# Start-up of the GRU scan: zeroing the PSUM gate banks, projecting the first two blocks, and seeding the first steps on chip

A Trainium2 kernel in Tile, reviewed for correctness before it was run.

## The reference

~~~python
import numpy as np
import jax
import jax.numpy as jnp
def _softmax(x, axis=-1):
    return jax.nn.softmax(x, axis=axis)
def _gelu(x):
    return jax.nn.gelu(x, approximate=True)
def _silu(x):
    return jax.nn.silu(x)
def _sigmoid(x):
    return jax.nn.sigmoid(x)
def _layernorm(x, axis=-1, eps=1e-05):
    m = jnp.mean(x, axis=axis, keepdims=True)
    v = jnp.var(x, axis=axis, keepdims=True)
    return (x - m) / jnp.sqrt(v + eps)
def _scatter_add(tgt, idx, src, axis=0):
    return tgt.at[idx].add(src)
def _segment_sum(src, seg, n):
    return jax.ops.segment_sum(src, seg, n)
kernel_name = 'mk_adaln_ffn_d1_seqx_r4_c4f3bc'
def setup_inputs(seed: int=0):
    np.random.seed(seed)
    _w = jnp.asarray
    def _rec_inputs():
        import jax
        import jax.numpy as jnp
        _rk = jax.random.key(seed)
        x = -1.394e-06 + 0.9999 * jax.random.normal(jax.random.fold_in(_rk, 1), (8, 256, 512), jnp.float32)
        _lenS = 256 - jax.random.randint(jax.random.fold_in(_rk, 7), (8,), 0, max(1, 256 // 4) + 1, jnp.int32)
        _lenS2 = 256 - jax.random.randint(jax.random.fold_in(_rk, 8), (8,), 0, max(1, 256 // 4) + 1, jnp.int32)
        cond_2048 = -0.00499425 + 1.0058 * jax.random.normal(jax.random.fold_in(_rk, 11), (8, 512), jnp.float32)
        return (x, cond_2048)
    x, cond_2048 = _rec_inputs()
    def _L0_cond_setup():
        import jax, jax.numpy as jnp
        import numpy as np
        B, T, D = (16, 128, 512)
        key = jax.random.key(seed)
        k0, k1, k2, k3 = jax.random.split(key, 4)
        scale = 1.0 / np.sqrt(D)
        return {'initial_state': jax.random.normal(k0, (B, D), jnp.float32), 'inputs': jax.random.normal(k1, (B, T, D), jnp.float32), 'W_ih': jax.random.normal(k2, (D, 3 * D), jnp.float32) * scale, 'W_hh': jax.random.normal(k3, (D, 3 * D), jnp.float32) * scale, 'b_ih': jnp.zeros((3 * D,), jnp.float32), 'b_hh': jnp.zeros((3 * D,), jnp.float32)}
    _L0_cond_all = _L0_cond_setup()
    _L0_cond_in = {k: v for k, v in _L0_cond_all.items() if k in ('W_ih', 'W_hh', 'b_ih', 'b_hh')}
    del _L0_cond_all
    def _L0_ffn_setup():
        import jax, jax.numpy as jnp
        import numpy as np
        H = 512
        E = 8
        TOPK = 2
        I_MOE = 256
        I_SH = 1024
        def _silu_and_mul(gu):
            g, u = jnp.split(gu, 2, axis=-1)
            return jax.nn.silu(g) * u
        key = jax.random.key(seed)
        ks = jax.random.split(key, 6)
        s = lambda *sh: 1.0 / np.sqrt(sh[-2])
        hidden_states = jax.random.normal(ks[0], (2, 256, H), dtype=jnp.float32)
        w_gate = jax.random.normal(ks[1], (H, E), dtype=jnp.float32) * (1.0 / np.sqrt(H))
        w_gate_up = jax.random.normal(ks[2], (E, H, 2 * I_MOE), dtype=jnp.float32) * (1.0 / np.sqrt(H))
        w_down = jax.random.normal(ks[3], (E, I_MOE, H), dtype=jnp.float32) * (1.0 / np.sqrt(I_MOE))
        w_sh_gate_up = jax.random.normal(ks[4], (H, 2 * I_SH), dtype=jnp.float32) * (1.0 / np.sqrt(H))
        w_sh_down = jax.random.normal(ks[5], (I_SH, H), dtype=jnp.float32) * (1.0 / np.sqrt(I_SH))
        return {'hidden_states': hidden_states, 'w_gate': w_gate, 'w_gate_up': w_gate_up, 'w_down': w_down, 'w_sh_gate_up': w_sh_gate_up, 'w_sh_down': w_sh_down}
    _L0_ffn_all = _L0_ffn_setup()
    _L0_ffn_in = {k: v for k, v in _L0_ffn_all.items() if k in ('w_gate', 'w_gate_up', 'w_down', 'w_sh_gate_up', 'w_sh_down')}
    del _L0_ffn_all
    return {'x': x, 'cond_2048': cond_2048, 'L0_cond_W_ih': _L0_cond_in['W_ih'], 'L0_cond_W_hh': _L0_cond_in['W_hh'], 'L0_cond_b_ih': _L0_cond_in['b_ih'], 'L0_cond_b_hh': _L0_cond_in['b_hh'], 'L0_ffn_w_gate': _L0_ffn_in['w_gate'], 'L0_ffn_w_gate_up': _L0_ffn_in['w_gate_up'], 'L0_ffn_w_down': _L0_ffn_in['w_down'], 'L0_ffn_w_sh_gate_up': _L0_ffn_in['w_sh_gate_up'], 'L0_ffn_w_sh_down': _L0_ffn_in['w_sh_down']}
def reference(x, cond_2048, L0_cond_W_ih, L0_cond_W_hh, L0_cond_b_ih, L0_cond_b_hh, L0_ffn_w_gate, L0_ffn_w_gate_up, L0_ffn_w_down, L0_ffn_w_sh_gate_up, L0_ffn_w_sh_down):
    import jax
    import jax.numpy as jnp
    def _L0_cond_ref(initial_state, inputs, W_ih, W_hh, b_ih, b_hh):
        import jax, jax.numpy as jnp
        import numpy as np
        B, T, D = (16, 128, 512)
        def cell(h, x):
            gi = x @ W_ih + b_ih
            gh = h @ W_hh + b_hh
            i_r, i_z, i_n = jnp.split(gi, 3, axis=-1)
            h_r, h_z, h_n = jnp.split(gh, 3, axis=-1)
            r = jax.nn.sigmoid(i_r + h_r)
            z = jax.nn.sigmoid(i_z + h_z)
            n = jnp.tanh(i_n + r * h_n)
            h_new = (1.0 - z) * n + z * h
            return (h_new, h_new)
        xs = jnp.swapaxes(inputs, 0, 1)
        _, hs = jax.lax.scan(cell, initial_state, xs)
        return jnp.swapaxes(hs, 0, 1)
    def _L0_ffn_ref(hidden_states, w_gate, w_gate_up, w_down, w_sh_gate_up, w_sh_down):
        import jax, jax.numpy as jnp
        import numpy as np
        H = 512
        E = 8
        TOPK = 2
        I_MOE = 256
        I_SH = 1024
        def _silu_and_mul(gu):
            g, u = jnp.split(gu, 2, axis=-1)
            return jax.nn.silu(g) * u
        orig_shape = hidden_states.shape
        x = hidden_states.reshape(-1, orig_shape[-1])
        router_logits = x @ w_gate
        probs = jax.nn.softmax(router_logits, axis=-1)
        topk_w, topk_ids = jax.lax.top_k(probs, TOPK)
        topk_w = topk_w / jnp.sum(topk_w, axis=-1, keepdims=True)
        combine = jnp.sum(topk_w[..., None] * jax.nn.one_hot(topk_ids, E, dtype=x.dtype), axis=1)
        gu = jnp.einsum('th,ehf->etf', x, w_gate_up)
        act = _silu_and_mul(gu)
        eo = jnp.einsum('eti,eih->eth', act, w_down)
        routed = jnp.einsum('te,eth->th', combine, eo)
        shared = _silu_and_mul(x @ w_sh_gate_up) @ w_sh_down
        return (routed + shared).reshape(orig_shape)
    x = x + _L0_ffn_ref(_L0_cond_ref(cond_2048, x, L0_cond_W_ih, L0_cond_W_hh, L0_cond_b_ih, L0_cond_b_hh), L0_ffn_w_gate, L0_ffn_w_gate_up, L0_ffn_w_down, L0_ffn_w_sh_gate_up, L0_ffn_w_sh_down)
    return x
_drawn_inputs = setup_inputs
def setup_inputs(seed=0):
    import zlib
    import numpy as np
    out = dict(_drawn_inputs(seed))
    spreads = {'L0_cond_b_ih': (0.0, 0.1), 'L0_cond_b_hh': (0.0, 0.339)}
    factors = {}
    for name, (base, spread) in spreads.items():
        noise = np.random.default_rng([zlib.crc32(name.encode()), seed]).standard_normal(out[name].shape)
        drawn = base * np.exp(spread * noise) if base else spread * noise
        out[name] = jnp.asarray(drawn.astype(out[name].dtype))
    for name, factor in factors.items():
        out[name] = (out[name] * factor).astype(out[name].dtype)
    return out
~~~

## The kernel before

This version passed the check below.

Parts that the change does not touch are left out, as marked.

~~~python
from collections import deque
from contextlib import ExitStack
import concourse.bass as bass
import concourse.tile as tile
from concourse import mybir
from concourse.masks import make_identity, make_upper_triangular
from concourse._compat import with_exitstack
F32 = mybir.dt.float32
BF16 = mybir.dt.bfloat16
I32 = mybir.dt.int32
AF = mybir.ActivationFunctionType
ALU = mybir.AluOpType
AX = mybir.AxisListType
PSUM = bass.MemoryType.PSUM
P = 128
TS = 16
SC = 4
NS = 2
NH = 4
@with_exitstack
def kernel_body(
    ctx: ExitStack,
    tc: tile.TileContext,
    x: bass.AP,
    h0: bass.AP,
    w_ih: bass.AP,
    w_hh: bass.AP,
    b_ih: bass.AP,
# ... lines 29 to 35 left out
):
    nc = tc.nc
    B, T, D = x.shape
    G3 = w_ih.shape[1]
    E = w_gate.shape[1]
    IM = w_down.shape[1]
    ISH = w_sh_down.shape[0]
    NQ = D // P
    NB = T // TS
    NSH = ISH // IM
    NF = IM // P
    assert B * TS == P and D == 512 and G3 == 3 * D and IM == 256 and ISH % IM == 0
    NTOK = B * T
    NT = (2 * NTOK - E) // P + E
    NM = NTOK // P
    NW = NQ + NF
    assert NT <= P and E * NW == 2 * 2 * 3 * NQ
    const = ctx.enter_context(tc.tile_pool(name="const", bufs=1))
    wts = ctx.enter_context(tc.tile_pool(name="wts", bufs=1))
    xpool = ctx.enter_context(tc.tile_pool(name="xpool", bufs=3))
    state = ctx.enter_context(tc.tile_pool(name="state", bufs=1))
    two = ctx.enter_context(tc.tile_pool(name="two", bufs=2))
    three = ctx.enter_context(tc.tile_pool(name="three", bufs=3))
    dram = ctx.enter_context(tc.tile_pool(name="dram", bufs=1, space=bass.MemoryType.DRAM))
    ps_gru = ctx.enter_context(tc.tile_pool(name="ps_gru", bufs=1, space=PSUM))
    ps_mm = ctx.enter_context(tc.tile_pool(name="ps_mm", bufs=3, space=PSUM))
    ps_o = ctx.enter_context(tc.tile_pool(name="ps_o", bufs=2, space=PSUM))
    ctx.enter_context(tc.manual_schedule())
    x_tiles = {}
    NG = 4
    turns = [(j, c, slice(32 * j + TS * c, 32 * j + TS * (c + 1))) for j in range(4) for c in range(2)]
    def load_x(k):
        xt = xpool.tile([P, NG, P], F32, tag="x", name=f"x_{k}")
        v = x.rearrange("(g c) t (j m) -> j c t g m", c=2, j=4)
        for j, c, ps in turns:
            nc.sync.dma_start(xt[ps], v[j, c, k * TS : (k + 1) * TS])
        x_tiles[k] = xt
    def load_x_plain(k):
        xt = xpool.tile([P, D], F32, tag="x", name=f"x_{k}")
        src = x[:, k * TS : (k + 1) * TS, :]
        nc.sync.dma_start(xt, src if k else src.rearrange("b t d -> t b d"))
        x_tiles[k] = xt
    we = wts.tile([P, E, NW, D], F32, name="we")
    wih = we[:, E - 2 : E].rearrange("p e w n -> p (e w n)").rearrange("p (q n) -> p q n", q=NQ)
    whh = we[:, E - 4 : E - 2].rearrange("p e w n -> p (e w n)").rearrange("p (q n) -> p q n", q=NQ)
    bias = const.tile([P, G3], F32, name="bias")
    bias_h = we[:, 0, 0:2].rearrange("p w n -> p (w n)")
    load_x_plain(0)
    for q in range(NQ):
        if q == NQ - 1:
            nc.sync.dma_start(bias, b_ih.partition_broadcast(P))
            nc.sync.dma_start(bias_h, b_hh[0 : 2 * D].partition_broadcast(P))
        nc.sync.dma_start(wih[:, q], w_ih.rearrange("(p q) n -> q p n", q=NQ)[q])
    load_x_plain(1)
    w_hh_v = w_hh.rearrange("(q p) n -> p q n", p=P)
    for g in (0, 2, 1):
        cols = slice(g * D, (g + 1) * D)
        nc.sync.dma_start(whh[:, :, cols], w_hh_v[:, :, cols])
    load_x(2)
    h = we[:, 0, 3, 0:P].rearrange("p (q i) -> p q i", q=NQ)
    nc.vector.memset(h, 0.0)
    h0v = h0.rearrange("b (q j i) -> b j q i", q=NQ, j=4)
    for j in range(4):
        nc.scalar.dma_start(h[32 * j : 32 * j + B], h0v[:, j])
    nc.scalar.activation(const.tile([P, 1], F32, name="warm"), h[:, 0, B : B + 1], AF.Sigmoid)
    wg = wts.tile([P, NQ, 32], F32, name="wg")
    nc.vector.memset(wg, 0.0)
    wsu = [wts.tile([P, NQ, 2, IM], F32, name=f"wsu_{c}") for c in range(NSH)]
    wsd = [wts.tile([P, NF, D], F32, name=f"wsd_{c}") for c in range(NSH)]
    loads = deque()
    def load(*parts):
        def issue():
            for tile_, src in parts:
                nc.gpsimd.dma_start(tile_, src)
        loads.append(issue)
    def load_shared():
        load((wg[:, :, 0:E], w_gate.rearrange("(q p) e -> p q e", p=P)))
        up = w_sh_gate_up.rearrange("d (two c f) -> two c d f", two=2, f=IM)
        down = w_sh_down.rearrange("(c f p) n -> c p f n", p=P, f=NF)
        for c in range(NSH):
            for two_i in range(2):
                src = up[two_i, c].rearrange("(q p) f -> p q f", p=P)
                for qs in (slice(0, NQ // 2), slice(NQ // 2, NQ)):
                    load((wsu[c][:, qs, two_i, :], src[:, qs]))
            for f in range(NF):
                load((wsd[c][:, f, :], down[c][:, f, :]))
    def load_up(e):
        for q in range(NQ):
            load((we[:, e, q, :], w_gate_up[e, q * P : (q + 1) * P, :]))
    def load_down(e):
        for f in range(NF):
            load((we[:, e, NQ + f, :], w_down[e, f * P : (f + 1) * P, :]))
    def load_expert(e):
        load_up(e)
        load_down(e)
    seeds = [const.tile([P, SC, 2 * P], F32, name=f"seeds_{i}") for i in range(NS)]
    seeds_n = [const.tile([P, SC, P], F32, name=f"seeds_n_{i}") for i in range(NS)]
    seed_hn = we[:, 0, 2, 0:P]
    states = [const.tile([P, NQ, 32], F32, name=f"hT_{i}") for i in range(NH)]
    nc.vector.memset(seeds[0], 0.0)
    ident = const.tile([P, P], F32, name="ident")
    make_identity(nc, ident)
    banks = {g: ps_gru.tile([P, D], F32, name=f"ps_{g}") for g in ("rn", "z", "x")}
    for bank in banks.values():
        nc.tensor.matmul(
            bank[:, 0 : 2 * P], seeds[0][:, 0, 0:P], seeds[0][:, 0], start=True, stop=True
        )
    gate_of = {"r": banks["rn"][:, 0:P], "n": banks["rn"][:, P : 2 * P], "z": banks["z"][:, 0:P]}
    xT_of = {}
    def turn_x_plain(k):
        ps = ps_o.tile([P, NQ, P], F32, tag="po", name=f"xTp_{k}")
        xt = x_tiles.pop(k)
        for q in range(NQ):
            nc.tensor.transpose(ps[:, q, :], xt.rearrange("p (m q) -> p q m", q=NQ)[:, q], ident)
        xT_of[k] = two.tile([P, NG, NQ, 32], F32, tag="xrT", name=f"xT_{k}")
        nc.vector.tensor_copy(
            xT_of[k].rearrange("p g q s -> p q g s"), ps.rearrange("p q (g s) -> p q g s", g=NG)
        )
    turn_x_plain(0)
    for st in [seed_hn, *seeds[1:], *states]:
        nc.vector.memset(st, 0.0)
    tri = const.tile([P, P], BF16, name="tri")
    make_upper_triangular(nc, tri, val=1.0, diag=False)
    ones = const.tile([P, P], BF16, name="ones")
    nc.gpsimd.memset(ones, 1.0)
    before = const.tile([P, E, E], F32, name="before")
    upto = const.tile([P, E, E], F32, name="upto")
    nc.gpsimd.memset(before, 0.0)
    nc.gpsimd.memset(upto, 0.0)
    for e in range(E):
        if e:
            nc.gpsimd.memset(before[:, e, 0:e], 1.0)
        nc.gpsimd.memset(upto[:, e, 0 : e + 1], 1.0)
    blank = const.tile([P, P], F32, name="blank")
    nc.gpsimd.memset(blank, 0.0)
    counted = deque(range(0, D, 2 * NM))
    def counting(name, n, base, step, channel):
        at = counted.popleft()
        i = we[:, 1, 3, at : at + n].bitcast(I32)
        nc.gpsimd.iota(i, [[step, n]], base=base, channel_multiplier=channel)
        f = const.tile([P, n], F32, name=name)
        nc.vector.tensor_copy(f, i)
        return f
    part = counting("part", 1, 0, 0, 1)
    first_place = counting("first_place", E, 0, NTOK, 0)
    full = counting("full", NM, 0, P, 0)
# ... lines 182 to 184 left out
    seq_i = const.tile([P, 1], I32, name="seq_i")
    nc.gpsimd.iota(seq_i, [[0, 1]], base=0, channel_multiplier=1)
    nc.vector.tensor_scalar(seq_i, seq_i, TS.bit_length() - 1, None, ALU.arith_shift_right)
    nc.vector.tensor_scalar(seq_i, seq_i, T - TS, None, ALU.mult)
    nc.vector.tensor_tensor(row_of, row_of, seq_i, ALU.add)
    said_0 = const.tile([P, E, 2], F32, name="said_0")
    said = [const.tile([P, 2, 2], F32, name=f"said_{i}") for i in range(1, 3)]
    sel = const.tile([P, E], F32, name="sel")
    nc.vector.tensor_reduce(
        sel, ident.rearrange("p (q x) -> p x q", q=4)[:, 0:E, :], AX.X, ALU.add
    )
    gi_later = const.tile([P, 4, 3, P], F32, name="gi")
    gi_first = we[:, 2, 0:3].rearrange("p w n -> p (w n)").rearrange("p (j g n) -> p j g n", j=4, g=3)
    gi_first_dram = [
        dram.tile([TS // SC, 4, SC, B, (2 - i) * P], F32, name=f"gid_{'rz' if i == 0 else 'n'}_first")
        for i in (1, 0)
    ]
    gi_dram = [
        [
            dram.tile([4, B, TS, P], F32, name=f"gid_n_{i}"),
            dram.tile([4, B, TS, 2 * P], F32, name=f"gid_rz_{i}"),
        ]
        for i in range(1, NB)
    ]
    gi_dram.insert(0, None)
    b_hn = b_hh[2 * D : G3].rearrange("(q j i) -> j q i", q=NQ, j=4)
    for j in range(4):
        nc.gpsimd.dma_start(
            seed_hn[32 * j : 32 * j + B].rearrange("b (q i) -> b q i", q=NQ),
            b_hn[j].partition_broadcast(B),
        )
    for tile_ in seeds_n:
        nc.gpsimd.tensor_copy(tile_, seed_hn.unsqueeze(1).broadcast_to([P, SC, P]))
    rows = dram.tile([B, T, D], F32, name="rows")
    listed = dram.tile([E * NM + 1, P, 2], F32, name="listed")
    dealt = dram.tile([E * NM + 1, P, D], F32, name="dealt")
    vacant = we[:, 1, 0].rearrange("p (l v) -> p l v", v=2)[:, 0:P]
    lanes = we[:, 1, 1, 0:P].bitcast(I32)
    nc.gpsimd.iota(lanes, [[T, B], [1, TS]], base=0, channel_multiplier=0)
    nc.vector.memset(vacant[:, :, 1], 0.0)
    nc.vector.tensor_copy(vacant[:, :, 0], lanes)
    nothing = we[:, 1, 2]
    nc.gpsimd.memset(nothing, 0.0)
    load((listed[0:P], vacant), (listed[P : E * NM + 1], vacant[0 : E * NM + 1 - P]))
    load((dealt[E * NM], nothing))
    spare = deque()
    def for_transposes(shape, name):
        spare.rotate(-1)
        n = shape[0] * (shape[1] if len(shape) > 1 else 1)
        bank = spare[0][:, 0:n]
        return bank if len(shape) == 1 else bank.rearrange("p (a b) -> p a b", b=shape[1])
    turned_x = {}
    def transpose_x(k):
        xT = two.tile([P, NG, NQ, 32], F32, tag="xrT", name=f"xT_{k}")
        nc.vector.transpose(
            xT.rearrange("p g q s -> p (g q s)"), x_tiles.pop(k).rearrange("p g (i q) -> p g q i", q=NQ)
        )
        xT_of[k] = xT
        if k + 1 < NB:
            load_x(k + 1)
    def multiply(ps, lhs, rhs, start, stop):
        for c in range(4):
            nc.tensor.matmul(
                ps[32 * c : 32 * c + 32],
                lhs(c),
                rhs,
                start=start,
                stop=stop,
                skip_group_check=True,
            )
    def columns(t_):
        return lambda c: t_[:, 32 * c : 32 * c + 32]
    WINDOW = 1.1
    PER_STEP = 2 * NQ
    afterwards = deque()
    class Piece:
        def __init__(self, issue, end=None, parts=NQ, cost=1, size=P):
            self.issue, self.end, self.parts, self.cost, self.size = issue, end, parts, cost, size
            self.done = 0
        def left(self):
            return (self.parts - self.done) * self.cost
        def run(self, room):
            a, b = self.done, self.parts
            if room is not None:
                b = min(b, a + int(room / self.cost))
            if b > a or self.parts == 0:
                self.issue(slice(a * self.size, b * self.size))
            self.done = b
            if b == self.parts and self.end is not None:
                self.end()
            return (b - a) * self.cost
    def matmul_piece(issue, end=None):
        return Piece(issue, end)
    def afterward(cost, work):
        item = [cost, work]
        afterwards.append(item)
        def needed():
            while item in afterwards:
                afterwards.popleft()[1]()
        return needed
    held = deque(maxlen=3)
    def bank_of(shape, name):
# ... lines 287 to 291 left out
        return ps_mm.tile(shape, F32, tag="mm", name=name), readers
    def catch_up(room):
        while afterwards and (room is None or afterwards[0][0] <= room):
            cost, work = afterwards.popleft()
            work()
            if room is not None:
                room -= cost
    def project(k, g):
        box = {}
        def issue(q, cols):
            if q == 0 and cols.start == 0:
                if k in turned_x:
                    turned_x.pop(k)()
                box["ps"], _ = bank_of([P, D], f"gip_{k}_{g}")
            multiply(
                box["ps"][:, cols],
                lambda c: xT_of[k][:, c, q, :],
                wih[:, q, g * D + cols.start : g * D + cols.stop],
                start=(q == 0 and cols.start == 0),
                stop=(q == NQ - 1 and cols.stop == D),
            )
        def by_group(t_):
            return t_.rearrange("p (q j i) -> p j q i", q=NQ, j=4)
        def end():
            gi = gi_later if k else gi_first
            to_gi = gi[:, :, g, :].rearrange("p j (q i) -> p j q i", q=NQ)
            bias_g = by_group(bias[:, g * D : (g + 1) * D])
            if k == 0:
                nc.vector.tensor_tensor(to_gi, by_group(box["ps"]), bias_g, ALU.add)
            else:
                nc.scalar.copy(to_gi, by_group(box["ps"]))
                nc.gpsimd.tensor_tensor(to_gi, to_gi, bias_g, ALU.add)
            if g > 0:
                projected.add((k, "rzn"[g]))
            if g > 0 and k == 0:
                send_first(g, 0)
            elif g > 0:
                to = gi_dram[k][g % 2].rearrange("j b t n -> (b t) j n")
                if g == 1:
                    nc.sync.dma_start(to.rearrange("p j (a n) -> p j a n", a=2), gi[:, :, 0:2, :])
                else:
                    nc.sync.dma_start(to, gi[:, :, 2, :])
        return [
            matmul_piece(lambda cols, q=q: issue(q, cols), end if q == NQ - 1 else None)
            for q in range(NQ)
        ]
    projected = set()
    def send_first(g, c):
        rows_ = slice(SC * B * c, SC * B * (c + 1))
        to = gi_first_dram[g % 2][c].rearrange("j t b n -> (t b) j n")
        if g == 1:
            nc.scalar.dma_start(to.rearrange("p j (a n) -> p j a n", a=2), gi_first[rows_, :, 0:2, :])
        else:
            nc.scalar.dma_start(to, gi_first[rows_, :, 2, :])
    def load_seeds(c, of="nz"):
        k, o = divmod(c * SC, TS)
        steps = slice(o, o + SC)
        for g in of:
            assert (k, g) in projected
            tile_, at_row = (seeds_n[c % NS], B) if g == "n" else (seeds[c % NS], 0)
            for j in range(4):
                if k:
                    src = gi_dram[k][int(g != "n")][j, :, steps, :]
                else:
                    src = gi_first_dram[int(g != "n")][o // SC, j].rearrange("t b n -> b t n")
                by = nc.sync if c else nc.scalar if g == "z" else nc.gpsimd
                row = 32 * j + at_row
                by.dma_start(tile_[row : row + B], src)
    def open_gate(n, g):
        if n >= T:
            return
        c, t = divmod(n, SC)
        if g == "n":
            src = seeds_n[c % NS][:, t]
        else:
            src = seeds[c % NS][:, t].rearrange("p (a n) -> p a n", a=2)[:, "rz".index(g)]
        nc.scalar.copy(gate_of[g], src)
    whh_v = whh.rearrange("p q (a k j i) -> p q j a k i", a=3, k=NQ, j=4)
    hc_of = {}
    def new_hc(m):
        if m % 3 == 2:
            return we[:, 3, NQ:NW].rearrange("p w n -> p (w n)").rearrange(
                "p (g q s) -> p g q s", g=2 * NG, q=NQ
            )
        return two.tile([P, 2 * NG, NQ, 32], F32, tag="hc", name=f"hc_{m}")
    def hc_of_block(k):
        return hc_of[k // 2][:, NG * (k % 2) : NG * (k % 2) + NG]
    turned_gates = {g: state.tile([P, NQ, 32], F32, name=f"{g}T") for g in "rnz"}
    hn = state.tile([P, NQ, B], F32, name="hn")
    last_hn = state.tile([P, 1], F32, name="last_hn")
    def step(n):
        k, t = divmod(n, TS)
        c, ts = divmod(n, SC)
        hT, new = states[n % NH], states[(n + 1) % NH][:, :, 0:B]
        for g, gates in (("rn", slice(0, 3, 2)), ("z", slice(1, 2))):
            n_ = len(g)
            for q in range(NQ):
                for j in range(4):
                    nc.tensor.matmul(
                        banks[g][32 * j : 32 * j + B, 0 : n_ * P].rearrange(
                            "b (a k i) -> b a k i", a=n_, k=NQ
                        ),
                        hT[:, q, 0:B],
                        whh_v[:, q, j, gates],
                        start=False,
                        stop=(q == NQ - 1),
                        skip_group_check=True,
                    )
        def turned(g):
            gT = turned_gates[g]
            nc.vector.transpose(gT.rearrange("p a b -> p (a b)"), gate_of[g])
            return gT
        r, nT = turned("r")[:, :, 0:B], turned("n")
        nc.scalar.activation(r, r, AF.Sigmoid)
        open_gate(n + 1, "r")
        open_gate(n + 1, "n")
        nc.vector.tensor_tensor(r, nT[:, :, 0:B], r, ALU.mult)
        nc.vector.tensor_tensor(r, nT[:, :, B : 2 * B], r, ALU.add)
        nn = r
        nc.scalar.activation(nn, nn, AF.Tanh)
# ... lines 412 to 414 left out
        nc.vector.tensor_tensor(hn, hT[:, :, 0:B], nn, ALU.subtract)
        nc.gpsimd.tensor_copy(last_hn, hn[:, 0, 0:1])
        nc.vector.tensor_tensor(z, z, hn, ALU.mult)
        nc.vector.tensor_tensor(new, nn, z, ALU.add)
        if t == 0 and k % 2 == 0:
            hc_of[k // 2] = new_hc(k // 2)
        nc.scalar.copy(
            hc_of_block(k).rearrange("p g q (c t) -> p q g c t", t=TS)[:, :, :, :, t],
            new.rearrange("p q (g c) -> p q g c", c=2),
        )
    lg_of, rank_of, any_of, places_of, chosen, weight_of = {}, {}, {}, {}, {}, {}
    rows_at, rows_of = {}, {}
    count = const.tile([P, E], BF16, name="count")
    def choose(k):
        hc = hc_of_block(k)
        ps = bank_of([P, P + E], f"lgp_{k}")[0]
        for q in range(NQ):
            nc.tensor.matmul(
                ps[32 * q : 32 * q + 32, 0:P], wg[:, q, :], hc[:, :, q, :], start=True, stop=True
            )
        parts = two.tile([P, P], F32, tag="parts", name=f"parts_{k}", bufs=1)
        nc.scalar.copy(parts, ps[:, 0:P])
        lg_of[k] = ps, parts
    def sum_logits(k):
        ps, parts = lg_of[k]
        multiply(ps[:, P : P + E], columns(parts), sel, start=True, stop=True)
        lg = two.tile([P, E], F32, tag="lg", name=f"lg_{k}")
        nc.scalar.copy(lg, ps[:, P : P + E])
        lg_of[k] = lg
    def order_experts(k):
        lg = lg_of[k]
        of_j = lg.unsqueeze(1).broadcast_to([P, E, E])
        of_e = lg.unsqueeze(2).broadcast_to([P, E, E])
        gt = two.tile([P, E, E], F32, tag="gt", name=f"gt_{k}", bufs=1)
        eq = two.tile([P, E, E], F32, tag="eq", name=f"eq_{k}", bufs=1)
# ... lines 450 to 453 left out
        rank = two.tile([P, E], F32, tag="rank", name=f"rank_{k}")
        nc.vector.tensor_reduce(rank, gt, AX.X, ALU.add)
        rank_of[k] = rank
    def weigh(k):
        lg, rank = lg_of.pop(k), rank_of.pop(k)
        ch = two.tile([P, 2, E], F32, tag="ch", name=f"ch_{k}")
        for i in range(2):
            nc.vector.tensor_scalar(ch[:, i, :], rank, float(i), None, ALU.is_equal)
        any_ = two.tile([P, E], BF16, tag="any", name=f"any_{k}")
        nc.vector.tensor_tensor(any_, ch[:, 0, :], ch[:, 1, :], ALU.add)
        any_of[k] = any_
        gap8 = two.tile([P, E], F32, tag="gap8", name=f"gap8_{k}")
        nc.vector.tensor_tensor(gap8, ch[:, 0, :], ch[:, 1, :], ALU.subtract)
        nc.vector.tensor_tensor(gap8, gap8, lg, ALU.mult)
        gap = two.tile([P, 1], F32, tag="gap", name=f"gap_{k}")
        nc.vector.tensor_reduce(gap, gap8, AX.X, ALU.add)
        w2 = two.tile([P, 2], F32, tag="w2", name=f"w2_{k}")
# ... lines 471 to 489 left out
    def give_places(k):
        any_, ps = any_of.pop(k), places_of.pop(k)
        place = two.tile([P, E], F32, tag="place", name=f"place_{k}")
# ... lines 493 to 495 left out
        plf = two.tile([P, 2], F32, tag="plf", name=f"plf_{k}")
        nc.vector.tensor_reduce(plf, ch, AX.X, ALU.add)
        pl = two.tile([P, 2], I32, tag="pl", name=f"pl_{k}")
        nc.vector.tensor_copy(pl, plf)
        rows_at[k] = places_of[k] = pl
        if k == 0:
            last = two.tile([P, E], F32, tag="last", name="last", bufs=1)
            nc.vector.tensor_scalar(last, any_, ahead, behind, ALU.mult, ALU.add)
            places_of[k] = two.tile([P, E], I32, tag="pl_0", name="pl_0", bufs=1)
# ... lines 505 to 520 left out
    def send_rows(k):
        hr = two.tile([P, NG, P], F32, tag="y", name=f"hr_{k}")
# ... lines 523 to 528 left out
    def read_rows(k):
        rows_of[k] = two.tile([P, D], F32, tag="y", name=f"rb_{k}")
        nc.sync.dma_start(rows_of[k], rows[:, k * TS : (k + 1) * TS, :])
    def deal(tile_, at):
        nc.gpsimd.indirect_dma_start(
            out=dealt.rearrange("r p d -> (r p) d"),
# ... lines 535 to 541 left out
    def small(shape, tag, dtype=F32):
        return two.tile([P, *shape], dtype, tag=tag, name=tag, bufs=1)
# ... lines 544 to 609 left out
    def unit(name, box, lhs, w_up, w_down_, done, before_, apart=False):
# ... lines 611 to 616 left out
        def up_apart(first_q, half):
# ... lines 618 to 626 left out
            if half == 0:
                box["act"] = three.tile([P, IM], F32, tag="act", name=f"act_{name}")
                nc.scalar.activation(box["act"], box[key], AF.Sigmoid)
            nc.vector.tensor_tensor(box["act"], box[key], box["act"], ALU.mult)
        def up_end():
            box["act"] = three.tile([P, IM], F32, tag="act", name=f"act_{name}")
            gated(box["ps"], box["act"])
        def turn():
# ... lines 635 to 637 left out
            actT = two.tile([P, NF, P], F32, tag="again", name=f"actT_{name}")
# ... lines 639 to 651 left out
    def load_again(k):
        again[k] = two.tile([P, D], F32, tag="again", name=f"again_{k}")
        nc.sync.dma_start(again[k], x[:, k * TS : (k + 1) * TS, :])
    def shared_unit(m, u, n):
        c, f = divmod(u, NF)
        box = {}
        def up(two_i, qs):
# ... lines 659 to 671 left out
            if two_i == 1 and qs[-1] == NQ - 1:
                act = three.tile([P, 2 * P], F32, tag="act", name=f"act_s{u}_{m}")
# ... lines 674 to 680 left out
        def down(b, cols):
            k = 2 * m + b
            box["gated"]()
            if u == 0 and cols.start == 0:
                if k - 2 in summed:
                    summed.pop(k - 2)()
                po_of[k] = ps_o.tile([P, D], F32, tag="po", name=f"po_{k}")
# ... lines 688 to 705 left out
    def fetch_rows(i):
        if i < NT:
            xr_of[i] = xpool.tile([P, NG, P], F32, tag="x", name=f"xr_{i}")
# ... lines 709 to 713 left out
            )
            src = dealt[bass.ds(at, 1)].rearrange("o (g t) (j m) -> j t (o g) m", g=NG, j=4)
            for j in range(4):
                nc.sync.dma_start(xr_of[i][32 * j : 32 * j + 32], src[j])
    def tile_unit(i):
        box = {}
        apart = i == always - 1
        def before_():
            xrT = two.tile([P, NQ, P], F32, tag="xrT", name=f"xrT_{i}")
            nc.vector.transpose(
                xrT.rearrange("p q t -> p (q t)"),
                xr_of.pop(i).rearrange("p g (q i) -> p q g i", q=NQ),
            )
            box["xrT"] = xrT
            if i + 2 not in (always, always + 1):
                fetch_rows(i + 2)
        def weights(w):
            if "e" not in box:
# ... lines 732 to 736 left out
                )
            return we[:, bass.ds(box["e"], 1), w, :].rearrange("p o n -> p (o n)")
        def done(f, lhs, rhs):
            if apart and f < NF - 1:
                box["first"] = (lhs, rhs)
                return
            if apart:
                y = two.tile([P, D], F32, tag="y", name=f"y_{i}")
                for half in range(2):
                    cols = slice(half * IM, (half + 1) * IM)
                    ps = bank_of([P, IM], f"yp{half}_{i}")[0]
                    for n, (l, r) in enumerate((box["first"], (lhs, rhs))):
                        nc.tensor.matmul(ps, l, r[:, cols], start=(n == 0), stop=(n == NF - 1))
                    nc.vector.tensor_scalar(
                        y[:, cols], ps, laid["share"][:, i : i + 1], None, ALU.mult
                    )
            else:
                if f == 0:
                    box["y"] = bank_of([P, D], f"yp_{i}")[0]
                nc.tensor.matmul(box["y"], lhs, rhs, start=(f == 0), stop=(f == NF - 1))
                if f == NF - 1:
                    y = two.tile([P, D], F32, tag="y", name=f"y_{i}")
# ... lines 759 to 761 left out
            if f == NF - 1:
                seen = two.tile([P, 1], F32, tag="seen", name=f"seen_{i}")
                nc.gpsimd.tensor_copy(seen, y[:, D - 1 : D])
                nc.gpsimd.indirect_dma_start(
                    out=out.rearrange("b t d -> (b t) d"),
                    out_offset=bass.IndirectOffsetOnAxis(
                        ap=laid["row"][:, i : i + 1], axis=0
                    ),
                    in_=y,
                    in_offset=None,
                    compute_op=ALU.add,
                )
        return unit(
            f"t{i}",
            box,
            lambda q: box["xrT"][:, q, :],
            lambda q: weights(q),
            lambda f: weights(NQ + f),
            done,
            before_,
# ... lines 782 to 787 left out
    def feed_shared(m, u):
# ... lines 789 to 791 left out
        if len(down_later) > 2:
            queue.extend(down_later.popleft())
    def run_tile(stages):
        last, oldest = under_way["up"], under_way["turn"]
        ups = last[1] if last else []
        for work in [
            *(stages[0] if stages else []),
            *ups[: NQ // 2],
            *(oldest[2] if oldest else []),
            *ups[NQ // 2 : NQ - 1],
            *(oldest[3] if oldest else []),
            *ups[NQ - 1 :],
        ]:
            work()
        under_way.update(up=stages, turn=last)
    nc.vector.transpose(states[0].rearrange("p q b -> p (q b)"), h.rearrange("p q i -> p (q i)"))
    nc.vector.tensor_tensor(bias[:, 0 : 2 * D], bias[:, 0 : 2 * D], bias_h, ALU.add)
    first = [project(0, g) for g in range(3)]
    for q in range(NQ):
        for g in range(3):
            first[g][q].run(None)
    catch_up(None)
    load_seeds(0, "z")
    load_seeds(0, "n")
    load_shared()
    projections = deque()
    for k in range(1, NB):
        for g in range(3):
            projections.extend(project(k, g))
            if g == 0 and k + 1 < NB:
                projections.append(
                    Piece(lambda _: None, lambda k=k: turn_x_afterwards(k + 1), parts=0)
                )
    def turn_x_afterwards(k):
        turned_x[k] = afterward(1.1, lambda: transpose_x(k))
    turn_x_plain(1)
    ahead_of_it = 2 * NQ + 2
    while ahead_of_it:
        piece = projections.popleft()
        ahead_of_it -= piece.parts > 0
        piece.run(None)
    for g in gate_of:
        open_gate(0, g)
    for c in range(1, TS // SC):
        for g in (1, 2):
            send_first(g, c)
    load_seeds(1)
    due = spent = 0.0
    to_enter = deque()
    for k in range(NB):
        at = {}
        def when(t, cost, busy, work):
            at.setdefault(t, []).append((cost, busy, work))
        if k > 0:
            steps_ = (
# ... lines 847 to 850 left out
            for t, f, cost, busy in steps_:
                when(t + late, cost, busy, lambda f=f, k=k: f(k - 1))
            if k == 1:
                when(6, 0, 0.7, lambda k=k: weigh_all(k - 1))
            for i in range(2 if k > 1 else E):
                to_enter.append((k * TS + 8 + 2 * i, lambda k=k, i=i: enter(k - 1, i)))
            for i in range(2):
                when(12 + late + 2 * i, 0, 0, lambda k=k, i=i: deal_rows(k - 1, i))
        for e in range(E):
            when(2 + e, 0, 0, lambda k=k, e=e: nc.sync.dma_start(
                dealt[e * NM + k].rearrange("p (a n) -> p a n", n=P),
                blank.unsqueeze(1).broadcast_to([P, D // P, P]),
            ))
        if k > 1 and k % 2:
            for b in (3, 2):
                when(6, 0, 0, lambda k=k, b=b: load_again(k - b))
        if k == 2:
            for e in range(3):
                load_expert(e)
            load_up(3)
        if k == NB - 1:
            load_down(3)
            for e in (E - 2, E - 1):
                load_expert(e)
        quota = 33 * NQ if k < 2 else sum(p.left() for p in projections) / max(1, NB - 1 - k)
        while projections and quota > 0:
            quota -= projections[0].left()
            queue.append(projections.popleft())
        assert k == NB - 1 or len(projections) <= 13 * (NB - 2 - k), "the next block's are made"
        if k > 1:
            half = NSH * NF // 2
            for u in range(half):
                feed_shared(k // 2 - 1, half * (k % 2) + u)
        for t in range(TS):
            n = k * TS + t
            step(n)
            if (n + 1) % SC == 0 and n + 1 < T and (n + 1) // SC + NS - 1 < T // SC:
                load_seeds((n + 1) // SC + NS - 1)
            room = WINDOW
            for cost, busy, work in at.get(t, ()):
                work()
                spent += cost
                room -= busy
            if to_enter and to_enter[0][0] == n:
                to_enter.popleft()[1]()
            catch_up(room)
            if loads and (k < 2 or k == NB - 1 or t % 2):
                loads.popleft()()
            due += PER_STEP
            while queue and (queue[0].left() == 0 or due - spent >= queue[0].cost):
                spent += queue[0].run(due - spent)
                if queue[0].left() == 0:
                    queue.popleft()
            if not queue:
                spent = due
    assert not to_enter
    catch_up(None)
    spare.extend(banks.values())
    k = NB - 1
    assert not loads
    for e in (E - 4, E - 3):
        load_expert(e)
    MM = NQ
    behind_them = (8 + len(queue)) * MM
    routing = [
        (2 * MM, choose), (3 * MM, sum_logits), (4 * MM, order_experts), (4 * MM, weigh),
        (6 * MM, count_places), (6 * MM, give_places), (6 * MM, lambda k: enter(k, 0)), (6 * MM, lambda k: enter(k, 1)), (7 * MM, send_rows),
        (9 * MM, lambda k: lay_tiles(0)), (10 * MM, read_rows),
        (12 * MM, lambda k: deal_rows(k, 0)), (12 * MM, lambda k: deal_rows(k, 1)), (behind_them, lambda k: load_again(k - 1)),
        (behind_them, load_again), (15 * MM, lambda k: lay_tiles(1)),
        (22 * MM, lambda k: lay_tiles(2)), (26 * MM, lambda k: nc.gpsimd.drain()),
        (22 * MM, lambda k: fetch_rows(0)), (22 * MM, lambda k: fetch_rows(1)),
    ]
    while down_later:
        queue.extend(down_later.popleft())
    for u in range(NSH * NF):
        feed_shared(k // 2, u)
    while down_later:
        queue.extend(down_later.popleft())
    spent = 0.0
    while queue or routing:
        while routing and (spent >= routing[0][0] or not queue):
            routing.pop(0)[1](k)
        if queue:
            if len(queue) == 4:
                begun = [tile_unit(i) for i in range(2)]
                for stages in begun:
                    stages[0].pop()()
            queue.popleft().run(None)
            spent += MM
            catch_up(None)
        if loads:
            loads.popleft()()
    assert not loads
    tiles = nc.values_load(laid["steer"][0:1, NT : NT + 1], min_val=1, max_val=NT)
    def run_tiles(first, last):
        for i in range(first, last):
            run_tile(begun.pop(0) if begun else tile_unit(i))
        for _ in range(2):
            run_tile(None)
        assert not any(under_way.values())
    run_tiles(0, always)
    with tc.If(tiles > always):
# ... lines 954 to 956 left out
_INS = [
# ... lines 958 to 960 left out
_OUTS = [((8, 256, 512), "float32")]
def kernel(**inputs):
# ... lines 963 to 969 left out
    for name in _INS:
        a = _np.ascontiguousarray(inputs[name])
        arrays[f"in_{name}_dram"] = a
        args.append(nc.dram_tensor(f"in_{name}_dram", a.shape, _mybir.dt.from_np(a.dtype), kind="ExternalInput").ap())
    for i, (shape, dtype) in enumerate(_OUTS):
        dt = _mybir.dt.from_np(_np.dtype(dtype))
        args.append(nc.dram_tensor(f"out_{i}_dram", shape, dt, kind="ExternalOutput").ap())
# ... lines 977 to 981 left out
~~~

## The change

The change shortens the time before the first recurrent step. The first block's input projections go straight into the three GRU PSUM banks, and the seeds of the first two steps are taken from `gi_first` by small selection matmuls instead of a trip through DRAM. Most of the second block's projection is interleaved with the waits, its bias add is deferred to VectorE, and the x transpose moves to the front of the deferred work. The bank-zeroing matmuls read the zeroed `wg` tile, so they can start before the other set-up.

~~~diff
--- before.py
+++ after.py
@@ -15,8 +15,9 @@
 P = 128
 TS = 16
 SC = 4
 NS = 2
+NP = 2
 NH = 4
 @with_exitstack
 def kernel_body(
     ctx: ExitStack,
@@ -79,15 +80,17 @@
     wih = we[:, E - 2 : E].rearrange("p e w n -> p (e w n)").rearrange("p (q n) -> p q n", q=NQ)
     whh = we[:, E - 4 : E - 2].rearrange("p e w n -> p (e w n)").rearrange("p (q n) -> p q n", q=NQ)
     bias = const.tile([P, G3], F32, name="bias")
     bias_h = we[:, 0, 0:2].rearrange("p w n -> p (w n)")
+    wg = wts.tile([P, NQ, 32], F32, name="wg")
+    nc.vector.memset(wg, 0.0)
     load_x_plain(0)
     for q in range(NQ):
         if q == NQ - 1:
+            load_x_plain(1)
             nc.sync.dma_start(bias, b_ih.partition_broadcast(P))
             nc.sync.dma_start(bias_h, b_hh[0 : 2 * D].partition_broadcast(P))
         nc.sync.dma_start(wih[:, q], w_ih.rearrange("(p q) n -> q p n", q=NQ)[q])
-    load_x_plain(1)
     w_hh_v = w_hh.rearrange("(q p) n -> p q n", p=P)
     for g in (0, 2, 1):
         cols = slice(g * D, (g + 1) * D)
         nc.sync.dma_start(whh[:, :, cols], w_hh_v[:, :, cols])
@@ -97,10 +100,8 @@
     h0v = h0.rearrange("b (q j i) -> b j q i", q=NQ, j=4)
     for j in range(4):
         nc.scalar.dma_start(h[32 * j : 32 * j + B], h0v[:, j])
     nc.scalar.activation(const.tile([P, 1], F32, name="warm"), h[:, 0, B : B + 1], AF.Sigmoid)
-    wg = wts.tile([P, NQ, 32], F32, name="wg")
-    nc.vector.memset(wg, 0.0)
     wsu = [wts.tile([P, NQ, 2, IM], F32, name=f"wsu_{c}") for c in range(NSH)]
     wsd = [wts.tile([P, NF, D], F32, name=f"wsd_{c}") for c in range(NSH)]
     loads = deque()
     def load(*parts):
@@ -135,12 +136,23 @@
     nc.vector.memset(seeds[0], 0.0)
     ident = const.tile([P, P], F32, name="ident")
     make_identity(nc, ident)
     banks = {g: ps_gru.tile([P, D], F32, name=f"ps_{g}") for g in ("rn", "z", "x")}
-    for bank in banks.values():
+    zeros = wg.rearrange("p q e -> p (q e)")
+    def zero_bank(bank, part):
         nc.tensor.matmul(
-            bank[:, 0 : 2 * P], seeds[0][:, 0, 0:P], seeds[0][:, 0], start=True, stop=True
-        )
+            bank[:, part * P : (part + 1) * P],
+            zeros,
+            zeros,
+            start=(part == 0),
+            stop=(part > 0),
+            skip_group_check=True,
+        )
+    for part in range(2):
+        for bank in banks.values():
+            zero_bank(bank, part)
+    zero_bank(banks["rn"], 2)
+    zero_bank(banks["z"], 2)
     gate_of = {"r": banks["rn"][:, 0:P], "n": banks["rn"][:, P : 2 * P], "z": banks["z"][:, 0:P]}
     xT_of = {}
     def turn_x_plain(k):
         ps = ps_o.tile([P, NQ, P], F32, tag="po", name=f"xTp_{k}")
@@ -151,8 +163,10 @@
         nc.vector.tensor_copy(
             xT_of[k].rearrange("p g q s -> p q g s"), ps.rearrange("p q (g s) -> p q g s", g=NG)
         )
     turn_x_plain(0)
+    zero_bank(banks["x"], 2)
+    zero_bank(banks["x"], 3)
     for st in [seed_hn, *seeds[1:], *states]:
         nc.vector.memset(st, 0.0)
     tri = const.tile([P, P], BF16, name="tri")
     make_upper_triangular(nc, tri, val=1.0, diag=False)
@@ -212,10 +226,8 @@
         nc.gpsimd.dma_start(
             seed_hn[32 * j : 32 * j + B].rearrange("b (q i) -> b q i", q=NQ),
             b_hn[j].partition_broadcast(B),
         )
-    for tile_ in seeds_n:
-        nc.gpsimd.tensor_copy(tile_, seed_hn.unsqueeze(1).broadcast_to([P, SC, P]))
     rows = dram.tile([B, T, D], F32, name="rows")
     listed = dram.tile([E * NM + 1, P, 2], F32, name="listed")
     dealt = dram.tile([E * NM + 1, P, D], F32, name="dealt")
     vacant = we[:, 1, 0].rearrange("p (l v) -> p l v", v=2)[:, 0:P]
@@ -226,8 +238,15 @@
     nothing = we[:, 1, 2]
     nc.gpsimd.memset(nothing, 0.0)
     load((listed[0:P], vacant), (listed[P : E * NM + 1], vacant[0 : E * NM + 1 - P]))
     load((dealt[E * NM], nothing))
+    pick = we[0 : SC * B, 2, 3, 0 : 6 * SC * B].rearrange("p (s m) -> p s m", s=SC)
+    nc.gpsimd.memset(pick, 0.0)
+    nc.gpsimd.tensor_copy(
+        pick[:, :, 2 * B : 3 * B], ident[0 : SC * B, 0 : SC * B].rearrange("p (s b) -> p s b", s=SC)
+    )
+    for tile_ in seeds_n:
+        nc.gpsimd.tensor_copy(tile_, seed_hn.unsqueeze(1).broadcast_to([P, SC, P]))
     spare = deque()
     def for_transposes(shape, name):
         spare.rotate(-1)
         n = shape[0] * (shape[1] if len(shape) > 1 else 1)
@@ -301,9 +320,12 @@
         def issue(q, cols):
             if q == 0 and cols.start == 0:
                 if k in turned_x:
                     turned_x.pop(k)()
-                box["ps"], _ = bank_of([P, D], f"gip_{k}_{g}")
+                if k == 0:
+                    box["ps"] = banks[("rn", "z", "x")[g]]
+                else:
+                    box["ps"], _ = bank_of([P, D], f"gip_{k}_{g}")
             multiply(
                 box["ps"][:, cols],
                 lambda c: xT_of[k][:, c, q, :],
                 wih[:, q, g * D + cols.start : g * D + cols.stop],
@@ -317,47 +339,78 @@
             to_gi = gi[:, :, g, :].rearrange("p j (q i) -> p j q i", q=NQ)
             bias_g = by_group(bias[:, g * D : (g + 1) * D])
             if k == 0:
                 nc.vector.tensor_tensor(to_gi, by_group(box["ps"]), bias_g, ALU.add)
+                if g > 0:
+                    projected.add((k, "rzn"[g]))
+                return
+            if g in biased:
+                biased.pop(g)()
+            nc.scalar.copy(to_gi, by_group(box["ps"]))
+            if k == 1:
+                biased[g] = afterward(0.66, lambda: add_bias(nc.vector, to_gi, bias_g))
             else:
-                nc.scalar.copy(to_gi, by_group(box["ps"]))
-                nc.gpsimd.tensor_tensor(to_gi, to_gi, bias_g, ALU.add)
-            if g > 0:
-                projected.add((k, "rzn"[g]))
-            if g > 0 and k == 0:
-                send_first(g, 0)
-            elif g > 0:
-                to = gi_dram[k][g % 2].rearrange("j b t n -> (b t) j n")
-                if g == 1:
-                    nc.sync.dma_start(to.rearrange("p j (a n) -> p j a n", a=2), gi[:, :, 0:2, :])
-                else:
-                    nc.sync.dma_start(to, gi[:, :, 2, :])
+                add_bias(nc.gpsimd, to_gi, bias_g)
+        def add_bias(engine, to_gi, bias_g):
+            engine.tensor_tensor(to_gi, to_gi, bias_g, ALU.add)
+            if g == 0:
+                return
+            projected.add((k, "rzn"[g]))
+            to = gi_dram[k][g % 2].rearrange("j b t n -> (b t) j n")
+            if g == 1:
+                nc.sync.dma_start(to.rearrange("p j (a n) -> p j a n", a=2), gi_later[:, :, 0:2, :])
+            else:
+                nc.sync.dma_start(to, gi_later[:, :, 2, :])
         return [
             matmul_piece(lambda cols, q=q: issue(q, cols), end if q == NQ - 1 else None)
             for q in range(NQ)
         ]
     projected = set()
+    biased = {}
     def send_first(g, c):
         rows_ = slice(SC * B * c, SC * B * (c + 1))
         to = gi_first_dram[g % 2][c].rearrange("j t b n -> (t b) j n")
         if g == 1:
-            nc.scalar.dma_start(to.rearrange("p j (a n) -> p j a n", a=2), gi_first[rows_, :, 0:2, :])
+            nc.gpsimd.dma_start(to.rearrange("p j (a n) -> p j a n", a=2), gi_first[rows_, :, 0:2, :])
         else:
-            nc.scalar.dma_start(to, gi_first[rows_, :, 2, :])
-    def load_seeds(c, of="nz"):
+            nc.gpsimd.dma_start(to, gi_first[rows_, :, 2, :])
+    def load_seeds(c):
         k, o = divmod(c * SC, TS)
-        steps = slice(o, o + SC)
-        for g in of:
+        steps = slice(o, o + SC) if c else slice(NP, SC)
+        for g in "nz":
             assert (k, g) in projected
             tile_, at_row = (seeds_n[c % NS], B) if g == "n" else (seeds[c % NS], 0)
             for j in range(4):
                 if k:
                     src = gi_dram[k][int(g != "n")][j, :, steps, :]
                 else:
                     src = gi_first_dram[int(g != "n")][o // SC, j].rearrange("t b n -> b t n")
-                by = nc.sync if c else nc.scalar if g == "z" else nc.gpsimd
                 row = 32 * j + at_row
-                by.dma_start(tile_[row : row + B], src)
+                if c:
+                    nc.sync.dma_start(tile_[row : row + B], src)
+                else:
+                    nc.gpsimd.dma_start(tile_[row : row + B, NP:], src[:, NP:])
+    def pick_seeds(s, gates, at, ps):
+        for j in range(4):
+            nc.tensor.matmul(
+                ps[32 * j : 32 * j + 32],
+                pick[:, s, at : at + 32],
+                gi_first[0 : SC * B, j, gates, :],
+                start=(s == 0),
+                stop=(s == NP - 1),
+                skip_group_check=True,
+            )
+    def first_seeds():
+        rz = banks["rn"].rearrange("p (s g n) -> p s g n", s=NP, g=2)
+        n = banks["x"][:, 0 : NP * P].rearrange("p (s n) -> p s n", s=NP)
+        for s in range(NP):
+            pick_seeds(s, slice(0, 2), 2 * B, rz[:, s])
+        for s in range(NP):
+            pick_seeds(s, slice(2, 3), B, n[:, s : s + 1])
+        nc.scalar.copy(seeds[0][:, 0:NP], rz.rearrange("p s g n -> p s (g n)"))
+        nc.vector.tensor_tensor(
+            seeds_n[0][:, 0:NP], n, seed_hn.unsqueeze(1).broadcast_to([P, NP, P]), ALU.add
+        )
     def open_gate(n, g):
         if n >= T:
             return
         c, t = divmod(n, SC)
@@ -804,38 +857,45 @@
         ]:
             work()
         under_way.update(up=stages, turn=last)
     nc.vector.transpose(states[0].rearrange("p q b -> p (q b)"), h.rearrange("p q i -> p (q i)"))
-    nc.vector.tensor_tensor(bias[:, 0 : 2 * D], bias[:, 0 : 2 * D], bias_h, ALU.add)
-    first = [project(0, g) for g in range(3)]
-    for q in range(NQ):
-        for g in range(3):
-            first[g][q].run(None)
-    catch_up(None)
-    load_seeds(0, "z")
-    load_seeds(0, "n")
-    load_shared()
     projections = deque()
-    for k in range(1, NB):
+    for k in range(2, NB):
         for g in range(3):
             projections.extend(project(k, g))
             if g == 0 and k + 1 < NB:
                 projections.append(
                     Piece(lambda _: None, lambda k=k: turn_x_afterwards(k + 1), parts=0)
                 )
     def turn_x_afterwards(k):
         turned_x[k] = afterward(1.1, lambda: transpose_x(k))
+        afterwards.rotate(1)
+    first, second = [[project(k, g) for g in range(3)] for k in range(2)]
+    for q in range(NQ - 1):
+        for g in range(3):
+            first[g][q].run(None)
     turn_x_plain(1)
-    ahead_of_it = 2 * NQ + 2
-    while ahead_of_it:
-        piece = projections.popleft()
-        ahead_of_it -= piece.parts > 0
-        piece.run(None)
+    for q in range(NQ - 1):
+        second[0][q].run(None)
+    nc.vector.tensor_tensor(bias[:, 0 : 2 * D], bias[:, 0 : 2 * D], bias_h, ALU.add)
+    for g in range(3):
+        first[g][NQ - 1].run(None)
+    for c in range(TS // SC):
+        for g in (1, 2):
+            send_first(g, c)
+    load_seeds(0)
+    load_shared()
+    for q in range(NQ - 1):
+        second[1][q].run(None)
+    first_seeds()
     for g in gate_of:
         open_gate(0, g)
-    for c in range(1, TS // SC):
-        for g in (1, 2):
-            send_first(g, c)
+    second[0][NQ - 1].run(None)
+    for q in range(NQ - 1):
+        second[2][q].run(None)
+    projections.extendleft(second[g][NQ - 1] for g in (2, 1))
+    catch_up(None)
+    turn_x_afterwards(2)
     load_seeds(1)
     due = spent = 0.0
     to_enter = deque()
     for k in range(NB):
@@ -856,9 +916,9 @@
                 to_enter.append((k * TS + 8 + 2 * i, lambda k=k, i=i: enter(k - 1, i)))
             for i in range(2):
                 when(12 + late + 2 * i, 0, 0, lambda k=k, i=i: deal_rows(k - 1, i))
         for e in range(E):
-            when(2 + e, 0, 0, lambda k=k, e=e: nc.sync.dma_start(
+            when(2 + e + 3 * (k == 0), 0, 0, lambda k=k, e=e: nc.sync.dma_start(
                 dealt[e * NM + k].rearrange("p (a n) -> p a n", n=P),
                 blank.unsqueeze(1).broadcast_to([P, D // P, P]),
             ))
         if k > 1 and k % 2:
~~~

## The check

The check is the build for the chip, then a run in the instruction-level simulator with its race detector on. The run must end, and the outputs must be finite and agree with the reference within bounds. The ways it can end:

A. it passes
B. a data race: two accesses to the same memory (SBUF, PSUM or DRAM) that nothing orders, a PSUM bank conflict among them
C. a semaphore race: a wait that different increments can meet, or an increment or clear that is not ordered with a wait and can change what the wait sees
D. deadlock or hang: instructions wait on each other for ever, whether the build finds the cycle, the simulator stops, or the run times out
E. NaN or inf turns up in an output or on the way
F. wrong values: finite, but they differ from the reference by more than the check allows
G. a read of memory that was never written or still holds another tile's data, or an access out of bounds
H. the build refuses the kernel: no space, an operand or instruction that the hardware rules do not allow, or a check of the builder such as low-precision accumulation
I. the chip stops the program with an error

## The review, before the run

The riskiest area is the written-bits of the gate banks, because `step` accumulates with `start=False` onto seeds that ScalarE wrote.

**Bank `rn`.** `project(0, 0)` now uses it, then `pick_seeds`. For s=0 each of the four quadrant matmuls has `start=True`, which clears that quadrant's bits and sets columns 0-255. For s=1 `start=False` meets clear bits in columns 256-511 and overwrites. All 512 columns end set, so `open_gate(0, "r")` and `open_gate(0, "n")` land where the bits are set. Earlier readers are the VectorE add in `end` and the ScalarE copy in `first_seeds`. Both precede the next writer in program order, and Tile orders them.

**Banks `z` and `x`.** `project(0, 1)` sets all columns of `z` in each quadrant, so the seed there is kept. In `x`, s=0 clears and sets 0-127, and s=1 sets 128-255. The `zero_bank` calls with `start=False` follow a part-0 `start=True` on the same bank, so they overwrite and never add to unwritten PSUM.

**Selection matrix.** `pick` is `[32, 4, 48]` with `pick[s*8+b, s, 16+b] = 1`.
- A window at 16 puts step s into output rows 0-7, the r/z rows.
- A window at 8 puts it into rows 8-15, matching `at_row = B` for n.
- The last window ends at 48, in bounds.
- Block 0 is loaded as `"b t d -> t b d"`, so row t*8+b of `gi_first` is the right one.
- Unpicked rows become exact zeros. Adding `seed_hn` gives `b_hn` in rows 0-7 and the n projection in rows 8-15, as the old seeds did.

**Aliases in `we`.** `pick` lies in `we[0:32, 2, 3]`, while `gi_first` is `we[:, 2, 0:3]` and `seed_hn` is `we[:, 0, 2]`. None overlap in the code shown. The expert loads over these regions are queued only at k == 2, behind tracked readers.

**Seeds for steps 2 and 3.** `load_seeds(0)` writes only `NP:` of chunk 0, disjoint from `first_seeds`. It reads DRAM tiles filled by `send_first(g, 0)`, a tracked dependency. Both are on the gpsimd queue, after `pick` and the `seeds_n` copies, so no earlier engine needs anything queued behind them.

**`ps_mm`, three slots.** `gip_1_0`, `gip_1_1` and `gip_1_2` fill it. `gip_1_0` is evacuated by `second[0][NQ - 1]` before the fourth allocation, `gip_2_0`. The two unfinished groups are first in `projections` and finish at step 0 (4+4 of 8 units).

**Deferred bias, the least trusted place.** `biased.pop(g)()` protects only its own gate, but the r part leaves together with z in `add_bias` for g == 1. If `project(2, 0)` ended first, block 1's r would be overwritten before it was sent. Counting steps:
- `catch_up(None)` adds the g=0 bias before the loop.
- Step 0 has room 1.1, so `transpose_x(2)` runs. The queue then finishes g=1 and g=2 of block 1.
- Step 1 runs the g=1 add (0.66) and issues the r/z DMA. `project(2, 0)` then gets 8 of its 16 units.
- Step 2 runs the g=2 add, then ends `project(2, 0)`. Tile makes that copy wait for the DMA.

`load_seeds(4)` comes at n=11, well after both `projected` entries exist.

**`afterwards.rotate(1)`.** The transpose of block k needs the slot of `xT_{k-2}`, whose projections are all issued before it is queued. Moving it forward is safe. The other deferred items keep their relative order.

**Queue length.** 183 pieces enter the loop, as before, so the quota and its assert are unchanged.

**`wg` as zeros.** It is fully memset before use, and its weight DMA is queued later behind the PE reads.

**Operands.** The K=32 matmuls start at partition 0 with outputs at 0/32/64/96. The n add has one PSUM input. No new SBUF tile is made. Selection by 1.0 in fp32 should not disturb the values materially.

Chances: A 0.87, B 0.03, C 0.01, D 0.02, E 0.01, F 0.03, G 0.01, H 0.02, I 0.00.

Forecast: A.

## The result

The version passed the check. It also gave the right result on a Trainium2 chip.

## Which parts matter

Each of these was run through the same check:

- the change without its part at lines 139 to 217 (from `for bank in banks.values():`) of the kernel before: passed the check

## Why

**Written-bits of the gate banks.** `step` accumulates with `start=False` onto seeds that ScalarE copied in. As the Trainium skill's "PSUM — Partial Sum Buffer" page states, engine writes leave the bits alone, so a matmul must have set them.
- In `rn`, `start=(s == 0)` in `pick_seeds` clears a quadrant's bits once and sets columns 0-255. The s=1 matmul finds columns 256-511 clear and overwrites them. Columns 0-255, which are the r and n gates, stay set.
- In `z`, `project(0, 1)` sets all 512 columns in every quadrant, and no shown line clears them before `step`.

A `start=True` on every s would have been a small slip with a real cost. The s=1 matmul would clear the bits of columns 0-255, and step 0 would overwrite its r and n seeds. The values would be finite and wrong.

**The new form of the bank zeroing is not what carries this.** The change without its part at lines 139 to 217 passed as well. That variant brings back the old zeroing of columns 0-255 from `seeds[0]`, and the `seeds_n` copies at their earlier place. It agrees with the code: `project(0, g)` begins each quadrant with `start=(q == 0 and cols.start == 0)` and covers the whole bank.

**Selection windows.** `pick` has its ones at columns 16-23 of each step. The window at `2 * B` places step s in output rows 0-7. The window at `B` places it in rows 8-15, where `at_row` expects n. Swapping the offsets would add the input part of n to the rows that hold `b_hn`, inside the product with r, and give wrong values.

**Chunk 0 of the seeds.** The order in the code is: the full `seeds_n` copies, then `load_seeds(0)` on `NP:`, then `first_seeds` on `0:NP`. The last two touch disjoint columns. Had the full copies come after `load_seeds(0)`, the n seeds of steps 2 and 3 would have been replaced by `b_hn` and zeros.

**Block 1's r in `gi_later`.** It leaves only in the g=1 DMA, while `biased.pop(g)()` guards one gate. The count is:
- `catch_up(None)` runs the g=0 add before the loop.
- Step 0 spends its room of 1.1 on the transpose and its 8 units on the last pieces of g=1 and g=2.
- Step 1 runs the g=1 add (0.66), which issues the r/z DMA, and then 8 of the 16 units of `project(2, 0)`.
- Step 2 ends `project(2, 0)`, and its copy waits for that DMA.

The margin is one step. By the code shown, a g=1 add dearer than the 1.1 of room would break it: no step's `catch_up(room)` could take it, `project(2, 0)` would overwrite r first, and block 1 would be sent block 2's r when the end of `project(2, 1)` runs the guard for g=1.

**Bias order.** `bias_h` is added before any `first[g][NQ - 1].run(None)`, so every `end` reads the summed bias.

**What is not settled.** Only the part at lines 139 to 217 was taken out in a run, and that variant still zeroed columns 0-255 of the banks in the old way. The `pick_seeds` path, the deferred bias add and the moved transpose rest on the full version passing and on the reading above. The slips named here were not run.

## On a chip

This version also gave the right result on a Trainium2 chip, as the result states; the variant with the old zeroing is shown only in the simulator. PSUM bits and data left in the three GRU banks by an earlier kernel should not matter, because each quadrant of those banks first meets a matmul with `start=True`; that rests on the code and the skill's PSUM page, since a run after another kernel is not shown.

## The review in hindsight

The forecast was right. The step that decided it was the tracing of bits in `rn`: "each of the four quadrant matmuls has `start=True`" for s=0, then s=1 overwriting, so that the columns written by `open_gate` end set. The run without lines 139 to 217 agrees with the weight it put there, on the projection and `pick_seeds` and not on `zero_bank`, though that run kept the old zeroing.

It also saw that `biased.pop(g)()` does not protect r until the g=1 DMA, and closed this by counting steps where the guard alone proves nothing. The count of 183 pieces holds: 194 less 11 before, 181 plus 2 after.

One real gap remains. The count shows that the order holds with these costs, but the review did not say how thin the margin is: nothing in the code shown forces the g=1 add before `project(2, 0)` ends except the step budgets, which are the room of 1.1, the costs queued against it and the 8 units of each step.

## What to carry to other kernels

When a PSUM bank that is later seeded by ScalarE or VectorE gets a new earlier user, trace the written-bits per quadrant and column up to the first accumulating matmul, and count how many `start=True` matmuls touch the bank. When work is deferred into a budgeted queue, check which data each guard covers, and count trips for whatever leaves in another item's DMA. A tracker that follows program order keeps accesses ordered, but it cannot repair a program order in which the overwrite is issued first.
